# A change to a kernel

A Trainium2 kernel in raw Bass. Each change is traced through the code before it is run; then its result is given, and at the end why.

## The reference

~~~python
import numpy as np
import jax
import jax.numpy as jnp
def _softmax(x, axis=-1):
    return jax.nn.softmax(x, axis=axis)
def _gelu(x):
    return jax.nn.gelu(x, approximate=True)
def _silu(x):
    return jax.nn.silu(x)
def _sigmoid(x):
    return jax.nn.sigmoid(x)
def _layernorm(x, axis=-1, eps=1e-05):
    m = jnp.mean(x, axis=axis, keepdims=True)
    v = jnp.var(x, axis=axis, keepdims=True)
    return (x - m) / jnp.sqrt(v + eps)
def _scatter_add(tgt, idx, src, axis=0):
    return tgt.at[idx].add(src)
def _segment_sum(src, seg, n):
    return jax.ops.segment_sum(src, seg, n)
kernel_name = 'mk_sandwich_d1_jaxref_r4_e9ebc0'
def setup_inputs(seed: int=0):
    np.random.seed(seed)
    _w = jnp.asarray
    def _L0_attn_setup():
        import jax, jax.numpy as jnp
        import numpy as np
        B, S, HIDDEN = (2, 512, 1024)
        TP = 2
        PART = HIDDEN // TP
        NUM_HEADS = 16 // TP
        HEAD_DIM = PART // NUM_HEADS
        MASKED_BIAS = -10000.0
        key = jax.random.key(seed)
        k_x, k_wq, k_bq, k_wo, k_bo = jax.random.split(key, 5)
        x = jax.random.normal(k_x, (B, S, HIDDEN), dtype=jnp.float32)
        w_qkv = jax.random.normal(k_wq, (3 * PART, HIDDEN), dtype=jnp.float32) * 0.02
        b_qkv = jax.random.normal(k_bq, (3 * PART,), dtype=jnp.float32) * 0.02
        w_o = jax.random.normal(k_wo, (HIDDEN, PART), dtype=jnp.float32) * 0.02
        b_o = jax.random.normal(k_bo, (HIDDEN,), dtype=jnp.float32) * 0.02
        return {'x': x, 'w_qkv': w_qkv, 'b_qkv': b_qkv, 'w_o': w_o, 'b_o': b_o}
    _L0_attn_in = _L0_attn_setup()
    def _L0_ffn_setup():
        import jax, jax.numpy as jnp
        import numpy as np
        RANKS = (8, 16, 32, 64)
        TOPK = 1
        SCALING = 1.0 / 4
        key = jax.random.key(seed)
        ks = jax.random.split(key, 7)
        D_IN, D_OUT, MAX_R, N_RANKS = (1024, 1024, 64, len(RANKS))
        B_, S_ = (4, 512)
        return {'hidden_states': jax.random.normal(ks[0], (B_, S_, D_IN), jnp.float32), 'W': jax.random.normal(ks[1], (D_OUT, D_IN), jnp.float32) * 0.02, 'b': jax.random.normal(ks[2], (D_OUT,), jnp.float32) * 0.02, 'A': jax.random.normal(ks[3], (MAX_R, D_IN), jnp.float32) * 0.02, 'B': jnp.zeros((D_OUT, MAX_R), jnp.float32) + jax.random.normal(ks[4], (D_OUT, MAX_R), jnp.float32) * 0.02, 'gate_w': jax.random.normal(ks[5], (N_RANKS, D_IN), jnp.float32) * 0.02, 'gate_b': jax.random.normal(ks[6], (N_RANKS,), jnp.float32) * 0.02}
    _L0_ffn_in = _L0_ffn_setup()
    _d = {'L0_attn_x': _L0_attn_in['x'], 'L0_attn_w_qkv': _L0_attn_in['w_qkv'], 'L0_attn_b_qkv': _L0_attn_in['b_qkv'], 'L0_attn_w_o': _L0_attn_in['w_o'], 'L0_attn_b_o': _L0_attn_in['b_o'], 'L0_ffn_W': _L0_ffn_in['W'], 'L0_ffn_b': _L0_ffn_in['b'], 'L0_ffn_A': _L0_ffn_in['A'], 'L0_ffn_B': _L0_ffn_in['B'], 'L0_ffn_gate_w': _L0_ffn_in['gate_w'], 'L0_ffn_gate_b': _L0_ffn_in['gate_b']}
    _x0 = _d['L0_attn_x']
    _d['L0_attn_x'] = jax.random.normal(jax.random.fold_in(jax.random.key(seed), 1), (8, 512, 1024), dtype=_x0.dtype)
    del _x0
    return _d
def reference(L0_attn_x, L0_attn_w_qkv, L0_attn_b_qkv, L0_attn_w_o, L0_attn_b_o, L0_ffn_W, L0_ffn_b, L0_ffn_A, L0_ffn_B, L0_ffn_gate_w, L0_ffn_gate_b):
    def _L0_attn_ref(x, w_qkv, b_qkv, w_o, b_o):
        import jax, jax.numpy as jnp
        import numpy as np
        B, S, HIDDEN = (2, 512, 1024)
        TP = 2
        PART = HIDDEN // TP
        NUM_HEADS = 16 // TP
        HEAD_DIM = PART // NUM_HEADS
        MASKED_BIAS = -10000.0
        b, s, _ = x.shape
        qkv = x @ w_qkv.T + b_qkv
        q, k, v = jnp.split(qkv, 3, axis=-1)
        def to_heads(a):
            return a.reshape(b, s, NUM_HEADS, HEAD_DIM).transpose(0, 2, 1, 3)
        q, k, v = (to_heads(q), to_heads(k), to_heads(v))
        scores = jnp.einsum('bhfc,bhtc->bhft', k, q)
        causal = jnp.triu(jnp.ones((s, s), dtype=bool))
        scores = jnp.where(causal[None, None], scores, MASKED_BIAS)
        attn = jax.nn.softmax(scores, axis=-2)
        vals = jnp.einsum('bhft,bhfc->bhtc', attn, v)
        vals = vals.transpose(0, 2, 1, 3).reshape(b, s, PART)
        out = vals @ w_o.T + b_o
        return out
    def _L0_ffn_ref(hidden_states, W, b, A, B, gate_w, gate_b):
        import jax, jax.numpy as jnp
        import numpy as np
        RANKS = (8, 16, 32, 64)
        TOPK = 1
        SCALING = 1.0 / 4
        bsz, seq, d_in = hidden_states.shape
        out = jnp.einsum('bsd,od->bso', hidden_states, W) + b
        x = hidden_states.reshape(-1, d_in)
        scores = x @ gate_w.T + gate_b
        probs = jax.nn.softmax(scores, axis=-1)
        routing_weights, selected = jax.lax.top_k(probs, TOPK)
        routing_weights = routing_weights / jnp.sum(routing_weights, axis=-1, keepdims=True)
        lora_outputs = jnp.stack([x @ A[:r, :].T @ B[:, :r].T for r in RANKS], axis=1)
        sel = jnp.take_along_axis(lora_outputs, selected[:, :, None], axis=1)
        final = jnp.sum(sel * routing_weights[:, :, None], axis=1)
        return out + final.reshape(bsz, seq, -1)
    x = L0_attn_x
    x = x + _layernorm(_L0_attn_ref(_layernorm(x, axis=-1), L0_attn_w_qkv, L0_attn_b_qkv, L0_attn_w_o, L0_attn_b_o), axis=-1)
    x = x + _layernorm(_L0_ffn_ref(_layernorm(x, axis=-1), L0_ffn_W, L0_ffn_b, L0_ffn_A, L0_ffn_B, L0_ffn_gate_w, L0_ffn_gate_b), axis=-1)
    return x
_drawn_inputs = setup_inputs
def setup_inputs(seed=0):
    import zlib
    import numpy as np
    out = dict(_drawn_inputs(seed))
    spreads = {}
    factors = {'L0_ffn_b': 3.238, 'L0_ffn_gate_b': 22.242}
    for name, (base, spread) in spreads.items():
        noise = np.random.default_rng([zlib.crc32(name.encode()), seed]).standard_normal(out[name].shape)
        drawn = base * np.exp(spread * noise) if base else spread * noise
        out[name] = jnp.asarray(drawn.astype(out[name].dtype))
    for name, factor in factors.items():
        out[name] = (out[name] * factor).astype(out[name].dtype)
    return out
~~~

## The kernel

This version passes the check below. Parts that the changes do not touch are left out, as marked.

~~~python
from collections import namedtuple
from contextlib import ExitStack
import concourse.bass as bass
from concourse import mybir
ALU = mybir.AluOpType
ACT = mybir.ActivationFunctionType
AX = mybir.AxisListType
F32 = mybir.dt.float32
F32R = mybir.dt.float32r
U32 = mybir.dt.uint32
P = 128
EPS = 1e-5
MASKED = -10000.0
Programs = namedtuple("Programs", "sync gpsimd vector scalar tensor last_weights last_values", defaults=(None, None))
class Constants:
    def __init__(self, nc, ctx, NG, S):
        def sb(name, shape, dt):
            return ctx.enter_context(nc.sbuf_tensor(name, shape, dt))
        self.ident = sb("ident", [P, P], F32)
# ... lines 20 to 22 left out
        self.vt = sb("vt", [P, S], F32)
class Output:
    AHEAD = 4
    def __init__(self, nc, ctx, whole, S, D, PART, R, NAG):
        def sb(name, shape, dt, c=ctx):
            return c.enter_context(nc.sbuf_tensor(name, shape, dt))
        def sem(name):
            return whole.enter_context(nc.semaphore(name))
        KD, KV = D // P, PART // P
# ... lines 32 to 49 left out
        small = sb("small", [P, 2 * KD * (2 * PART + S) - used], F32)
# ... lines 51 to 56 left out
        self.floats = 2 * KV * D + 6 * PART + 2 * KD * (2 * PART + S) + 6 * D
# ... lines 58 to 94 left out
def attention_phase(nc, whole, x, wqkvT, bqk, bv, valsT, wl_late, vals_stored, ps_o, C, W, woT, bo, wagT, BT, gb):
    NB, S, D = x.shape
    E = wqkvT.shape[1]
    PART = E // 3
    HD = 64
    NH = PART // HD
    NPAIR = NH // 2
    KD = D // P
    NT = S // P
    assert NT == 4 and NH == 8 and S == 512
# ... lines 105 to 107 left out
    PT_BLOCKS = [(i, j, PT_OFF[j] + (i - j) * P) for j in range(NT) for i in range(j, NT)]
# ... lines 109 to 138 left out
    with ExitStack() as ctx:
        def sb(name, shape, dt, c=ctx):
            return c.enter_context(nc.sbuf_tensor(name, shape, dt))
        def sem(name):
            return whole.enter_context(nc.semaphore(name))
        wh_v = sb("wh_v", [P, KD, PART], F32R)
        wl_v = sb("wl_v", [P, KEPT, PART], F32R)
        with ExitStack() as shared:
            x3 = sb("x3", [P, 2, PART], F32, shared)
        wl_v_late = sb("wl_v_late", [P, KD - KEPT, PART], F32R)
        xs = sb("xs", [P, 3, D], F32)
        wh = sb("wh", [P, KD, 2 * PART], F32R)
        wl = sb("wl", [P, KD, 2 * PART], F32R)
        xTh = sb("xTh", [P, KD, S], F32R)
        xTl = sb("xTl", [P, KD, S], F32R)
        kst, qst = [], []
        for i in range(2):
            kst.append(sb(f"kst{i}", [P, 2, 2, S], F32R))
            qst.append(sb(f"qst{i}", [P, 2, S], F32R))
        RAW = 5
        with ExitStack() as early:
            raw = sb("raw", [P, RAW, 2 * PART], F32, early)
        v = sb("v", [P, NT, NH, 2 * HD], F32R)
# ... lines 162 to 169 left out
        stats = sb("stats", [P, NT, 12], F32)
        mv = sb("mv", [P, NT, 2], F32)
        var_eps = sb("var_eps", [P, NT], F32)
        rstd = sb("rstd", [P, NT], F32)
        nmean = sb("nmean", [P, NT], F32)
# ... lines 175 to 184 left out
        ps_s = ctx.enter_context(nc.psum_tensor("ps_s", [P, 3 * 512], F32))
        ps_j = [ps_o[:, i, :] for i in range(2)]
        ps_t = [ctx.enter_context(nc.psum_tensor(f"ps_t{i}", [P, 512], F32)) for i in range(2)]
        ps_v = ctx.enter_context(nc.psum_tensor("ps_v", [P, 512], F32))
        x_landed = [sem(f"x_landed{i}") for i in range(NT)]
# ... lines 190 to 192 left out
        w_hi = sem("w_hi")
# ... lines 194 to 205 left out
        x0_hi = sem("x0_hi")
# ... lines 207 to 212 left out
        x_lo_dve = sem("x_lo_dve")
        x_lo_pool = sem("x_lo_pool")
        wl_back = sem("wl_back")
        k_full = sem("k_full")
        k_high = sem("k_high")
        k_low = sem("k_low")
        q_full = sem("q_full")
# ... lines 220 to 238 left out
        vlo_done = sem("vlo_done")
        vals_ready = sem("vals_ready")
        next_landed = [sem(f"next_landed{n}") for n in range(len(W.chunks))]
        next_hi = sem("next_hi")
        next_lo, next_lo_pool = W.next_lo, W.next_lo_pool
        def blocks(first, *steps):
            whole_room = PT[:, :]
            return bass.AP(tensor=whole_room.tensor, offset=first * P,
                           ap=[whole_room.ap[0], *([step * P, count] for step, count in steps), [1, P]])
        HIGH_ROWS = [blocks(HIGH_AT[0], (1, 4)), blocks(0, (1, 4)), blocks(0, (HIGH_AT[2], 2), (W_STEP, 2)),
                     blocks(0, (W_STEP, 4))]
        LOW_ROWS = [PT[:, LOW_AT * P + PT_OFF[j]:LOW_AT * P + PT_OFF[j] + (NT - j) * P] for j in range(NT)]
        P32 = HIGH_AT[2] + W_STEP
        HIGH_GROUPS = [blocks(HIGH_AT[0], (1, 4)), blocks(HIGH_AT[1], (1, 4)), blocks(P32, (HIGH_AT[3] - P32, 2))]
        LOW_GROUPS = [PT[:, LOW_AT * P + o:LOW_AT * P + o + n] for o, n in PT_GROUP]
        W_SPREAD = blocks(0, (W_STEP, 3))
        W_DIAGONAL = PT[:, DIAGONAL_AT * P:(DIAGONAL_AT + 3) * P]
        xf = x.rearrange("b s d -> (b s) d")
        vf = valsT.rearrange("b c t -> (b c) t")
        ident, mhalf, eps, vt = C.ident, C.mhalf, C.eps, C.vt
        W_CHUNKS = [[k] for k in range(KD)] + [[k, k + 1] for k in range(0, KD, 2)]
        def wh_chunk(n):
            ks = W_CHUNKS[n]
            return wh[:, ks[0], :] if len(ks) == 1 else wh_v[:, ks[0]:ks[0] + 2, :]
        def wl_chunk(n):
            ks = W_CHUNKS[n]
            if len(ks) == 1:
                return wl[:, ks[0], :]
            return wl_v[:, ks[0]:ks[0] + 2, :] if ks[0] < KEPT else wl_v_late[:, :, :]
        def wl_values(k):
            return wl_v[:, k, :] if k < KEPT else wl_v_late[:, k - KEPT, :]
        def raw_chunk(n):
            return raw[:, n % RAW, :] if n < KD else raw[:, n % RAW, :].rearrange("p (k c) -> p k c", k=2)
        def x_half(t, b, g):
            cols = slice(g * PART, (g + 1) * PART)
            if t < 3:
                return xs[:, t, cols]
            return x3[:, g, :]
        def x_tile(t, b):
            if t < 3:
                return xs[:, t, :].rearrange("p (g c) -> p g c", g=2)
            return x3[:, :, :]
        def x_turned(t, b, g):
            return x_half(t, b, g).rearrange("p (k t) -> p k t", k=4)
# ... lines 283 to 289 stand in the diff
        def k_bank(p, b):
            return ps_t[0] if p == 1 and isinstance(b, int) and b == 0 else ps_j[0]
        def turned(h, place):
            half = TURNED.get(h, [None] * 3)[place]
            return [] if half is None else [half]
        def between(table, h, part, b):
            return [(kind, p, b + ahead, ks) for kind, p, ahead, ks in table[h][part]]
        def sync(sp):
            def load_x(t, b):
                sp.dma_start(x_tile(t, b), xf[bass.ds(b * S + t * P, P), :].rearrange("p (g c) -> p g c", g=2))\
                    .then_inc(x_landed[t], 16)
            def dup_k(p, b):
                sp.wait_ge(k_low, 4 * b + p + 1)
                sp.dma_start(kst[p % 2][HD:P, 0, :, :].bitcast(F32), kst[p % 2][0:HD, 0, :, :].bitcast(F32)).then_inc(k_dup[p % 2], 16)
                sp.dma_start(kst[p % 2][0:HD, 1, :, :].bitcast(F32), kst[p % 2][HD:P, 1, :, :].bitcast(F32)).then_inc(k_dup[p % 2], 16)
            def store_vals(h, b):
                sp.wait_ge(vals_ready, 1 + 8 * b + h + 1)
                sp.dma_start(vf[bass.ds(b * PART + h * HD, HD), :], vt[0:HD, :]).then_inc(vals_stored, 16)
            def load_next(n):
                what, k, raw_place, _, _ = W.chunks[n]
                if what == "B":
                    for half in range(2):
                        sp.dma_start(raw_place[half * W.R:(half + 1) * W.R, :], BT[:, :]).then_inc(next_landed[n], 16)
                else:
                    source = woT if what == "wo" else wagT
                    sp.dma_start(raw_place, source[k * P:(k + 1) * P, :]).then_inc(next_landed[n], 16)
            def load_vals(n):
                sp.dma_start(W.vraw[:, n % 2, :, :], vals_tile(valsT, 0, n)).then_inc(W.v_landed[n % 2], 16)
            def body(b):
                sp.wait_ge(k_full, 4 * b + 1)
                for t in range(3):
                    load_x(t, b + 1)
                for h in range(SLOTS):
                    if h == 2:
                        sp.wait_ge(v_full, 4 * b + 4)
                        load_x(3, b + 1)
                    if h in (3, 5):
                        dup_k((h + 1) // 2, b)
                    if h in (7, 9):
                        dup_k((h - 7) // 2, b + 1)
                    if h >= 2:
                        store_vals(h - 2, b)
                    if h == 6:
                        sp.wait_ge(k_full, 4 * b + 5)
                        sp.dma_start(wl_v_late[:, :, :].bitcast(F32), wl_late[:, :, :]).then_inc(wl_back, 16)
            def last_body(b):
# ... lines 336 to 350 left out
                sp.wait_ge(q_full, 4 * b + 4)
# ... lines 352 to 372 left out
            def load_w(n):
# ... lines 374 to 378 left out
                if len(ks) == 1:
                    source = wqkvT[ks[0] * P:(ks[0] + 1) * P, 0:2 * PART]
                else:
                    source = wqkvT[ks[0] * P:(ks[0] + 2) * P, 2 * PART:3 * PART].rearrange("(k p) c -> p k c", p=P)
# ... lines 383 to 399 left out
        def gpsimd(pool):
# ... lines 401 to 424 left out
            def diagonal(h, b):
# ... lines 426 to 428 left out
                pool.tensor_tensor(W_DIAGONAL.rearrange("p (i t) -> p i t", i=3),
                                   ident[:, :].unsqueeze(1).to_broadcast([P, 3, P]),
                                   wn[:, q, 0:3].unsqueeze(2).to_broadcast([P, 3, P]), ALU.mult).then_inc(d_ready, 1)
            def normalise(h, b):
                H, q = 8 * b + h, h % 2
                for i in range(NT):
# ... lines 435 to 437 left out
            def split_x(g, b, tiles):
                for t in tiles:
                    if g == 0 or t == 1:
                        pool.wait_ge(x_hi_act, 6 * b + 4 * g + t - 5)
                    else:
                        pool.wait_ge(q_full, 4 * b)
                        pool.wait_ge(x_raw, 8 * b - 6 + 2 * t)
                        pool.tensor_tensor(hold[:, 1 + t:2 + t], mone[0:1, :], mone[0:1, :], ALU.mult)
                        pool.tensor_scalar(x_place(xTh, t, g), x_turned(t, b, g), 1.0, 1.0, ALU.mult, ALU.mult)\
                            .then_inc(x_hi_pool, 1)
                        pool.wait_ge(x_hi_pool, 2 * b + t - 3)
                    pool.tensor_tensor(x_place(xTl, t, g), x_turned(t, b, g), x_place(xTh, t, g).bitcast(F32),
# ... lines 450 to 463 left out
            def next_low(n):
                _, _, raw_place, hi, lo = W.chunks[n]
# ... lines 466 to 475 left out
            def tile_residual(n):
                pool.wait_ge(W.x_landed[0], 16 * (n + 1))
                for half in range(2):
                    pool.wait_ge(W.z_done, 2 + 2 * n + half + 1)
                    cols = slice(PART * half, PART * half + PART)
                    pool.tensor_tensor(W.x1[n][:, cols], W.xs[0][:, cols], W.z[:, cols], ALU.add).then_inc(W.x1_done, 1)
            def last_body(b):
                turns = ((W.z_done, 2), (W.zf_done, 2), (W.out_done, 2), (W.x2_full, 2), (W.x1_done, 2),
                         (W.out_stored[0], 16), (W.out_stored[1], 16), (W.f_done, 3))
                for at, (done, turn) in enumerate(turns):
                    pool.memset(hold[:, 5 + at:6 + at], 0.0).then_inc(done, turn)
# ... lines 487 to 505 left out
            pool.memset(ident[:, :], 0.0).then_inc(consts, 1)
# ... lines 507 to 512 left out
            for i in range(NT):
                pool.memset(cnt[:, i:i + 1], float(S - (i + 1) * P)).then_inc(consts, 1)
# ... lines 515 to 522 left out
            pool.affine_select(out=ident[:, :], in_=ident[:, :], compare_op=ALU.not_equal, fill=1.0, base=0,
# ... lines 524 to 526 left out
            for t in range(NT):
                layernorm(t, 0)
            pool.wait_ge(w_hi, 1)
# ... lines 530 to 533 left out
        def vector(dve):
# ... lines 535 to 543 left out
            def x0_low(t):
                for g in range(2):
                    dve.wait_ge(x0_hi, 2 * t + g + 1)
                    dve.tensor_tensor(x_place(xTl, t, g), x0_bank(t, g)[:, :].rearrange("p (k t) -> p k t", k=4),
                                      x_place(xTh, t, g).bitcast(F32), ALU.subtract).then_inc(x_lo_dve, 1)
# ... lines 549 to 551 left out
            def x_low(g, b):
                for t in ((2, 3) if g == 0 else (0,)):
                    dve.wait_ge(x_hi_act, 6 * b + 4 * g + t - 5)
                    dve.tensor_tensor(x_place(xTl, t, g), x_turned(t, b, g), x_place(xTh, t, g).bitcast(F32),
                                      ALU.subtract).then_inc(x_lo_dve, 1)
            def p_lo(h, g, b):
                n = PT_GROUP[g][1] // P
                dve.wait_ge(t_hi, 3 * (8 * b + h) + g + 1)
                dve.tensor_tensor(LOW_GROUPS[g].rearrange("p (n c) -> p n c", n=n),
                                  ps_t[g % 2][:, 0:n * P].rearrange("p (n c) -> p n c", n=n),
                                  HIGH_GROUPS[g].bitcast(F32), ALU.subtract).then_inc(t_lo, 1)
            def q_lo(p, b):
                dve.wait_ge(q_high, 4 * b + p + 1)
                for s in range(2):
                    own, other = (slice(0, HD), slice(HD, P)) if s == 0 else (slice(HD, P), slice(0, HD))
                    last = dve.scalar_tensor_tensor(
                        out=qst[p % 2][other, s, :], in0=ps_j[1][own, :], scalar=bqk_s[own, p:p + 1],
# ... lines 569 to 579 left out
            def v_lo(t, b):
                dve.wait_ge(v_high, 4 * b + t + 1)
                dve.tensor_tensor(v[:, t, :, HD:2 * HD], ps_j[t % 2][:, :].rearrange("p (h c) -> p h c", h=NH),
                                  v[:, t, :, 0:HD].bitcast(F32), ALU.subtract).then_inc(v_low, 1)
            def scores_max(h, b):
# ... lines 585 to 589 left out
                diag = ps_s[:, 384:1536].rearrange("p (i c) -> p i c", c=384)[:, :, 0:P]
                dve.copy_predicated(diag, m.unsqueeze(1).to_broadcast([P, 3, P]),
                                    masked[:, :].unsqueeze(1).to_broadcast([P, 3, P])).then_inc(mask_done, 1)
                dve.copy_predicated(ps_s[:, 896:1024], m, masked[:, :].to_broadcast([P, P])).then_inc(mask_done, 1)
                dve.wait_ge(mask_done, 2 * H + 2)
                for i in range(NT):
                    last = dve.tensor_reduce(nm[:, q, i:i + 1], ps_s[:, S_OFF[i]:S_OFF[i] + (i + 1) * P],
# ... lines 597 to 603 left out
            def vals_sum(h, b):
# ... lines 605 to 607 left out
                dve.scalar_tensor_tensor(out=vt[0:HD, :], in0=ps_v[0:HD, :], scalar=bv_s[:, h:h + 1],
                                         in1=vt[HD:P, :], op0=ALU.add, op1=ALU.add).then_inc(vals_ready, 1)
            def next_low(n):
                _, _, raw_place, hi, lo = W.chunks[n]
# ... lines 612 to 617 left out
            def tile_out(n, half, statistics=True):
                cols = slice(PART * half, PART * half + PART)
# ... lines 620 to 622 left out
                dve.tensor_tensor(W.y[n][:, cols], ps_j[half][:, :], W.bo_s[:, cols], ALU.add).then_inc(W.y_done, 1)
# ... lines 624 to 630 left out
            def tile_statistics(n):
                for half in range(2):
                    dve.wait_ge(W.x1_done, 2 + 2 * n + half + 1)
                    dve.bn_stats(W.stats[1][:, 6 * half:6 * half + 6], W.x1[n][:, PART * half:PART * half + PART])
                dve.drain()
                dve.bn_aggr(W.mv[4], W.stats[1]).then_inc(W.mv_ready[1], 1)
            def product_statistics(n):
                for half in range(2):
                    dve.bn_stats(W.stats[0][:, 6 * half:6 * half + 6], W.y[n][:, PART * half:PART * half + PART])
                dve.drain()
                dve.bn_aggr(W.mv[n], W.stats[0]).then_inc(W.mv_ready[0], 1)
            def tile_low():
                for g in range(2):
                    dve.wait_ge(W.x2_hi, g + 1)
                    dve.tensor_tensor(W.x2Tl[0][:, 4 * g:4 * g + 4, :],
                                      ps_s[:, 512 * g:512 * g + 512].rearrange("p (k t) -> p k t", k=4),
                                      W.x2Th[0][:, 4 * g:4 * g + 4, :].bitcast(F32), ALU.subtract).then_inc(W.x2_lo, 1)
            def lows(h, part, b):
                for kind, p, row, ks in between(BETWEEN, h, part, b):
                    if ks is not FIRST:
                        {"q": q_lo, "k": k_lo, "v": v_lo}[kind](p, row)
# ... lines 652 to 767 left out
            def split_w(n):
                dve.wait_ge(w_hi, n + 1)
# ... lines 770 to 774 left out
            for t in range(NT):
# ... lines 776 to 789 left out
        def scalar(act):
# ... lines 791 to 795 left out
            def x0_high(t):
                for g in range(2):
                    act.wait_ge(x0_full, 2 * t + g + 1)
                    act.activation(x_place(xTh, t, g), x0_bank(t, g)[:, :].rearrange("p (k t) -> p k t", k=4), ACT.Copy)\
                        .then_inc(x0_hi, 1)
# ... lines 801 to 803 left out
            def x_high(g, b):
                if g == 0:
                    act.wait_ge(x_read, b)
                else:
                    act.wait_ge(q_full, 4 * b)
                for t in range(4 if g == 0 else 2):
                    act.wait_ge(x_raw, 8 * b - 7 + 2 * t + g)
                    act.activation(x_place(xTh, t, g), x_turned(t, b, g), ACT.Copy).then_inc(x_hi_act, 1)
            def p_hi(h, g, b):
                n = PT_GROUP[g][1] // P
                act.wait_ge(t_full[g % 2], 2 * (8 * b + h) + g // 2 + 1)
                act.activation(HIGH_GROUPS[g], ps_t[g % 2][:, 0:n * P].rearrange("p (n c) -> p n c", n=n), ACT.Copy)\
                    .then_inc(t_hi, 1)
            def masked_spread(h, b):
                act.wait_ge(t_full[1], 2 * (8 * b + h) + 2)
                act.activation(W_SPREAD, ps_t[1][:, 0:3 * P].rearrange("p (n c) -> p n c", n=3), ACT.Copy)\
                    .then_inc(wt_ready, 1)
            def q_hi(p, b):
                act.wait_ge(q_full, 4 * b + p + 1)
                for s in range(2):
                    own = slice(0, HD) if s == 0 else slice(HD, P)
                    last = act.activation(qst[p % 2][own, s, :], ps_j[1][own, :], ACT.Identity,
                                          bias=bqk_s[own, p:p + 1])
                last.then_inc(q_high, 1)
            def k_hi(p, b):
                act.wait_ge(k_full, 4 * b + p + 1)
# ... lines 830 to 834 left out
            def v_hi(t, b):
                act.wait_ge(v_full, 4 * b + t + 1)
                act.activation(v[:, t, :, 0:HD], ps_j[t % 2][:, :].rearrange("p (h c) -> p h c", h=NH), ACT.Copy)\
                    .then_inc(v_high, 1)
            def exps(h, b):
# ... lines 840 to 842 left out
                for i in range(NT):
                    n = (i + 1) * P
                    last = act.activation(pr[:, q, S_OFF[i]:S_OFF[i] + n], ps_s[:, S_OFF[i]:S_OFF[i] + n], ACT.Exp,
                                          bias=nm[:, q, i:i + 1], accum_out=acc[:, q, i:i + 1])
                last.then_inc(exp_done, 1)
            def vals_lo_part(h, b):
# ... lines 849 to 851 left out
                act.activation(vt[HD:P, :], ps_v[HD:P, :], ACT.Copy).then_inc(vlo_done, 1)
            def next_high(n):
                what, _, raw_place, hi, _ = W.chunks[n]
# ... lines 855 to 861 left out
            def tile_norm(out_, in_, c, row, done, n=0):
# ... lines 863 to 865 left out
                for half in range(2):
                    cols = slice(PART * half, PART * half + PART)
                    act.activation(out_[:, cols], in_[:, cols], ACT.Identity, scale=W.rstd[row], bias=W.shift[row])\
                        .then_inc(done, 1)
            def tile_high():
                for g in range(2):
                    act.wait_ge(W.x2_full, 2 + g + 1)
                    act.activation(W.x2Th[0][:, 4 * g:4 * g + 4, :],
                                   ps_s[:, 512 * g:512 * g + 512].rearrange("p (k t) -> p k t", k=4), ACT.Copy)\
                        .then_inc(W.x2_hi, 1)
            def highs(h, part, b):
                for kind, p, row, ks in between(BETWEEN, h, part, b):
                    if ks is not FIRST:
                        {"q": q_hi, "k": k_hi, "v": v_hi}[kind](p, row)
# ... lines 880 to 991 left out
            def split_w(n):
                act.wait_ge(w_landed[n % RAW], 16 * (n // RAW + 1))
                act.activation(wh_chunk(n), raw_chunk(n), ACT.Copy).then_inc(w_hi, 1)
            normalise_x0()
            x0_high(0)
            x0_high(1)
            split_w(0)
            x0_high(2)
            x0_high(3)
            for n in range(1, KD + 2):
                split_w(n)
            act.wait_ge(bias_landed, 32)
            act.wait_ge(consts, 15)
            k_hi(0, 0)
            q_hi(0, 0)
            for n in range(KD + 2, len(W_CHUNKS)):
                split_w(n)
            k_hi(1, 0)
            q_hi(1, 0)
            with act.Fori(0, NB - 1) as b:
                body(b)
            last_body(NB - 1)
        def values(pe, h, b):
            H = 8 * b + h
            pe.wait_ge(t_lo, 3 * H + 3)
            pe.wait_ge(wt_ready, 1 + H + 1)
            if h == 0:
                pe.wait_ge(v_low, 4 * b + 4)
            pe.wait_ge(vals_ready, 1 + H)
            for j in range(NT):
                pe.matmul(ps_v[:, :], v[:, j, h, :], HIGH_ROWS[j], start=(j == 0), stop=False, skip_group_check=True)
                last = pe.matmul(ps_v[:, j * P:], v[:, j, h, :], LOW_ROWS[j], start=False, stop=(j == NT - 1),
                                 skip_group_check=True)
            last.then_inc(pv_done, 1)
        def masked_weights(pe, h, b):
            H = 8 * b + h
            pe.wait_ge(d_ready, H + 1)
            pe.wait_ge(t_lo, 3 * H + 2)
            pe.matmul(ps_t[1][:, 0:3 * P], ones[:, 0:1].to_broadcast([P, P]), W_DIAGONAL,
                      start=True, stop=True).then_inc(t_full[1], 1)
        def last_weights(pe):
            masked_weights(pe, NH - 1, NB - 1)
        def last_values(pe):
            values(pe, NH - 1, NB - 1)
        def tensor(pe):
            def transpose_x0(t):
                if t > 0:
                    pe.wait_ge(xn_ready, t + 1)
# ... lines 1040 to 1047 stand in the diff
                    last.then_inc(x0_full, 1)
            def transpose_x(t, g, b):
                pe.wait_ge(xn_ready, 4 * b + t + 1)
                if (t, g) == (0, 0):
                    pe.wait_ge(v_low, 4 * b)
                elif (t, g) == (1, 0):
                    pe.wait_ge(k_low, 4 * b - 1)
                elif (t, g) == (2, 1):
                    pe.wait_ge(q_low, 4 * b - 1)
                else:
                    pe.wait_ge(x_raw, 8 * b - 8 + 2 * t + g)
                    if (t, g) == (2, 0):
                        pe.wait_ge(exp_done, 8 * b - 4)
                for k in range(4):
                    last = pe.transpose(x_bank(t, g)[:, k * P:(k + 1) * P], x_half(t, b, g)[:, k * P:(k + 1) * P],
                                        ident[:, :])
                last.then_inc(x_full, 1)
            def bank_free(kind, p, b, last):
                if kind == "k":
                    if p == 3 and not last:
                        pe.wait_ge(x_raw, 8 * b + 4)
                    elif p == 2:
                        pe.wait_ge(v_low, 4 * b + 3)
                    else:
                        pe.wait_ge(k_low, 4 * b + p)
                elif p == 2 and not last:
                    pe.wait_ge(x_raw, 8 * b + 2)
                elif p == 2:
                    pe.wait_ge(v_low, 4 * b + 4)
                elif p == 3 and not last:
                    pe.wait_ge(x_raw, 8 * b + 8)
                else:
                    pe.wait_ge(q_low, 4 * b + p)
            def project(kind, p, b, ks, last=False):
                ps = k_bank(p, b) if kind == "k" else ps_j[1]
                first = isinstance(b, int) and b == 0 and p < 2
                if 0 in ks and not (first and (kind, p) != ("q", 1)):
                    bank_free(kind, p, b, last)
                c = (kind == "k") * PART + p * P
                if (kind, p) == ("k", 0) and not first:
                    if ks[0] in (0, 4):
                        pe.wait_ge(x_hi_act, 6 * b - (2 if ks[0] == 0 else 0))
                    if ks[0] == 4:
                        pe.wait_ge(x_hi_pool, 2 * b)
                    for w, xT in ((wh, xTh), (wl, xTh), (wh, xTl)):
                        if xT is xTl and ks[0] in (0, 4):
                            pe.wait_ge(x_lo_dve, 8 + 3 * b - (1 if ks[0] == 0 else 0))
                            pe.wait_ge(x_lo_pool, 5 * b - (3 if ks[0] == 0 else 0))
                        for k in ks:
                            done = pe.matmul(ps[:, :], w[:, k, c:c + P], xT[:, k, :],
                                             start=(k == 0 and w is wh and xT is xTh),
                                             stop=(k == KD - 1 and xT is xTl), skip_group_check=True)
                else:
                    for k in ks:
                        for w, xT in ((wh, xTh), (wh, xTl), (wl, xTh)):
                            done = pe.matmul(ps[:, :], w[:, k, c:c + P], xT[:, k, :],
                                             start=(k == 0 and w is wh and xT is xTh), stop=(k == KD - 1 and w is wl),
                                             skip_group_check=True)
                if KD - 1 in ks:
# ... lines 1107 to 1116 stand in the diff
                elif t == 0:
                    pe.wait_ge(wl_back, 16 * b + 16)
                    pe.wait_ge(k_low, 4 * b + 2)
                elif t == 1:
                    pe.wait_ge(q_low, 4 * b + 2)
                else:
                    pe.wait_ge(v_low, 4 * b + t - 1)
                for k in ks:
                    w_high = wh_v[:, k, :]
                    for xT, w in ((xTh, w_high), (xTh, wl_values(k)), (xTl, w_high)):
                        done = pe.matmul(ps_j[t % 2][:, :], xT[:, k, t * P:(t + 1) * P], w,
                                         start=(k == 0 and xT is xTh and w is w_high), stop=(k == KD - 1 and xT is xTl))
                if KD - 1 in ks:
                    done.then_inc(v_full, 1)
            def scores(h, b, behind=False):
                H, p, s = 8 * b + h, h // 2, h % 2
                if h % 2 == 0:
                    pe.wait_ge(q_low, 4 * b + p + 1)
                    pe.wait_ge(k_dup[p % 2], 32 * (2 * b + p // 2 + 1))
                if h > 0:
                    pe.wait_ge(exp_done, H)
                if behind:
                    pe.wait_ge(x_raw, 8 * b + 5)
                for i in range(NT):
                    for part in range(2):
                        last = pe.matmul(ps_s[:, S_OFF[i]:S_OFF[i] + (i + 1) * P],
                                         qst[p % 2][:, s, i * P:(i + 1) * P],
                                         kst[p % 2][:, s, part, 0:(i + 1) * P],
                                         start=(part == 0), stop=(part == 1), skip_group_check=True)
                last.then_inc(s_done, 1)
            def transpose_p(h, g, b):
                H = 8 * b + h
                if g == 0:
                    pe.wait_ge(p_ready, H + 1)
                    if h > 0:
                        pe.wait_ge(t_lo, 3 * H)
                elif g == 1:
                    pe.wait_ge(wt_ready, 1 + H)
                else:
                    pe.wait_ge(t_lo, 3 * H + 1)
                o, n = PT_GROUP[g]
                for i, j, at in PT_BLOCKS:
                    if o <= at < o + n:
                        last = pe.transpose(ps_t[g % 2][:, at - o:at - o + P],
                                            pr[:, h % 2, S_OFF[i] + j * P:S_OFF[i] + (j + 1) * P], ident[:, :])
                last.then_inc(t_full[g % 2], 1)
            def tile_product(n, half, ks):
# ... lines 1164 to 1170 left out
                for k in ks:
                    for a, w in ((W.vh, W.woh), (W.vh, W.wol), (W.vl, W.woh)):
                        done = pe.matmul(ps_j[half][:, :], a[:, n % 2, k, :], w[:, k, PART * half:PART * half + PART],
                                         start=(k == 0 and a is W.vh and w is W.woh), stop=(k == W.KV - 1 and a is W.vl))
                if ks[-1] == W.KV - 1:
                    done.then_inc(W.o_full, 1)
            def transpose_tile():
                pe.wait_ge(exp_done, 8 * NB)
                for g in range(2):
                    pe.wait_ge(W.x2n_ready, g + 1)
                    for k in range(4):
                        done = pe.transpose(ps_s[:, 512 * g + k * P:512 * g + (k + 1) * P],
                                            W.x2n[:, (4 * g + k) * P:(4 * g + k + 1) * P], ident[:, :])
                    done.then_inc(W.x2_full, 1)
            def step(kind, p, row, ks, last):
                if kind == "v":
                    project_v(p, row, ks)
                else:
                    project(kind, p, row, ks, last)
            def steps(h, part, b, last=False):
                items = between(BETWEEN_LAST if last else BETWEEN, h, part, b)
                if part == 0 and h >= 2 and len(items) == 1:
                    kind, p, row, ks = items[0]
                    items = [(kind, p, row, ks[:len(ks) // 2]), (kind, p, row, ks[len(ks) // 2:])]
                for n, (kind, p, row, ks) in enumerate(items):
                    step(kind, p, row, ks, last)
# ... lines 1197 to 1208 left out
                    turns(h, 0, b)
                    if h >= 2:
                        values(pe, h - 2, b)
                    if 1 <= h <= NH:
                        transpose_p(h - 1, 0, b)
                        transpose_p(h - 1, 1, b)
                    turns(h, 1, b)
                    steps(h, 1, b)
                    turns(h, 2, b)
                    if h + 1 in AHEAD:
                        scores(h + 1, b)
                    if 1 <= h <= NH:
                        transpose_p(h - 1, 2, b)
            def last_body(b):
                whole, first, second = range(W.KV), range(W.KV // 2), range(W.KV // 2, W.KV)
                scores(0, b)
                for h in range(NH):
                    if h < 5:
                        steps(h, 0, b, True)
                    else:
                        tile_product(h - 5, 1, first)
                        masked_weights(pe, h - 2, b)
                        tile_product(h - 5, 1, second)
                    if h >= 2:
                        values(pe, h - 2, b)
                    if h >= 1:
                        transpose_p(h - 1, 0, b)
                        transpose_p(h - 1, 1, b)
                    if h < 4:
                        steps(h, 1, b, True)
                    else:
                        tile_product(h - 4, 0, whole)
                    if h + 1 < NH:
                        scores(h + 1, b)
                    if h >= 1:
                        transpose_p(h - 1, 2, b)
                tile_product(3, 1, whole[:1])
                masked_weights(pe, NH - 2, b)
                tile_product(3, 1, whole[1:3])
                values(pe, NH - 2, b)
                transpose_tile()
                transpose_p(NH - 1, 0, b)
                transpose_p(NH - 1, 1, b)
# ... lines 1252 to 1273 stand in the diff
            with pe.Fori(0, NB - 1) as b:
                body(b)
            last_body(NB - 1)
        return Programs(sync, gpsimd, vector, scalar, tensor, last_weights, last_values)
def output_phase(nc, whole, x, valsT, vals_stored, ps_o, C, W, bf, out):
    NB, S, D = x.shape
    PART = valsT.shape[1]
    R = W.R
    RANKS = (8, 16, 32, 64)
    NG = len(RANKS)
    NAG = W.wagh.shape[2]
    GW = NAG // 3
    assert 3 * GW == NAG and GW <= 512 and 2 * GW < D
    U0 = D - 2 * GW
    G0 = U0 + R
    BANK_COLS = [(0, GW), (GW, 2 * GW), (2 * GW, D)]
    BANK_ORDER = (2, 0, 1)
    KD = D // P
    KV = PART // P
    H = 512
    LAST_PIECES = [(0, H), (H, H + H // 2), (H + H // 2, D)]
    with ExitStack() as ctx:
        def sb(name, shape, dt, c=ctx):
            return c.enter_context(nc.sbuf_tensor(name, shape, dt))
        def sem(name):
            return whole.enter_context(nc.semaphore(name))
        sb("weights_room", [P, W.floats], F32)
        wagh, wagl, woh, wol, Bh, Bl = W.wagh, W.wagl, W.woh, W.wol, W.Bh, W.Bl
        vraw, vh, vl, bo_s, z, x2n = W.vraw, W.vh, W.vl, W.bo_s, W.z, W.x2n
        stats, mv, var_eps, rstd, shift = W.stats, W.mv, W.var_eps, W.rstd, W.shift
        ident, mhalf, eps, keep = C.ident, C.mhalf, C.eps, C.keep
        y = [sb("y4", [P, D], F32), *W.y[1:], sb("y3", [P, D], F32)]
        xs = W.xs + [sb("xt1", [P, D], F32)]
        x1 = W.x1 + [sb(f"x1_{i}", [P, D], F32) for i in range(2, 4)]
        x2Th = W.x2Th + [sb("x2Th1", [P, KD, P], F32R)]
        x2Tl = W.x2Tl + [sb("x2Tl1", [P, KD, P], F32R)]
        bf_s = sb("bf_s", [P, D], F32)
        gb_s = W.gb_s
        scores = sb("scores", [P, NG], F32)
        pmax = sb("pmax", [P, 2], F32)
        tmax = sb("tmax", [P, 2], F32)
        bank_stats = sb("bank_stats", [P, 18], F32)
        um = sb("um", [P, R], F32)
# ... lines 1317 to 1341 left out
        def sync(sp):
            def load_v(b, i):
                sp.dma_start(vraw[:, i % 2, :, :], vals_tile(valsT, b, i)).then_inc(v_landed[i % 2], 16)
            def load_x(b, i):
                sp.dma_start(xs[(i + 1) % 2][:, :], xf[bass.ds(b * S + i * P, P), :])\
                    .then_inc(x_landed[(i + 1) % 2], 16)
            def body(b, left):
                for i in range(4):
# ... lines 1350 to 1355 left out
                    if i + 1 < left:
                        sp.wait_ge(out_done, 2 + 2 * (4 * b + i + 1))
                        sp.dma_start(outf[bass.ds(b * S + i * P, P), :], x1[i % 4][:, :]).then_inc(out_stored[i % 2], 16)
                        continue
                    for piece, (lo, hi) in enumerate(LAST_PIECES):
                        sp.wait_ge(out_done, 2 + 2 * (4 * b + i) + piece + 1)
                        sp.dma_start(outf[bass.ds(b * S + i * P, P), lo:hi], x1[i % 4][:, lo:hi])\
# ... lines 1363 to 1589 left out
        def tensor(pe, last_weights, last_values):
            def attention_product(b, i):
                n = 4 * b + i
                pe.wait_ge(v_ready, n + 1)
                for half in range(2):
                    pe.wait_ge(y_done, 2 * n - 1 + half)
                    cols = slice(H * half, H * half + H)
                    for k in range(KV):
                        for a, w in ((vh, woh), (vh, wol), (vl, woh)):
                            last = pe.matmul(ps_o[:, half, :], a[:, i % 2, k, :], w[:, k, cols],
                                             start=(k == 0 and a is vh and w is woh), stop=(k == KV - 1 and a is vl))
                    last.then_inc(o_full, 1)
            def transpose_x2(n):
                for g in range(2):
                    pe.wait_ge(x2n_ready, 2 * n + g + 1)
                    pe.wait_ge(x2_lo, 2 * n - 1 + g)
                    for k in range(4):
                        last = pe.transpose(ps_x[:, g, k * P:(k + 1) * P], x2n[:, (4 * g + k) * P:(4 * g + k + 1) * P],
                                            ident[:, :])
                    last.then_inc(x2_full, 1)
            LOW_READY = {4: 1, 5: 2, 6: 3}
            def low_rank(banks):
                for g in banks:
                    lo, hi = BANK_COLS[g]
                    for Bp in (Bh, Bl):
                        last = pe.matmul(ps_f[:, g, 0:hi - lo], uT[:, :], Bp[:, lo:hi], start=False,
                                         stop=(Bp is Bl), skip_group_check=True)
                    last.then_inc(f_full, 1)
            def ffn(b, i, last_tiles, first=False):
# ... lines 1619 to 1622 left out
                for m, g in enumerate(BANK_ORDER):
                    cols = slice(GW * g, GW * g + GW)
                    pe.wait_ge(f_done, 3 * n + m + 1)
                    for k in range(KD):
# ... lines 1627 to 1630 left out
                        for a, w in ((xh, wagh), (xh, wagl), (xl, wagh)):
                            last = pe.matmul(ps_f[:, g, 0:GW], a[:, k, :], w[:, k, cols],
                                             start=(k == 0 and a is xh and w is wagh), stop=False,
                                             skip_group_check=True)
                        if first and g == 2 and k == 1:
                            last_weights(pe)
                        if first and g == 2 and k == KD // 2:
                            last_values(pe)
                        if g == 1 and k == (0 if last_tiles else KD - 3):
                            pe.wait_ge(us_ready, n + 1)
                            pe.transpose(ps_u[:, 0:P], us[:, :], ident[:, :]).then_inc(ut_full, 1)
# ... lines 1642 to 1656 left out
            def body(b, last, first=False):
                for i in range(4):
                    ffn(b, i, last, first and i == 0)
# ... lines 1660 to 1666 left out
def build(nc, valsT, wl_late, out, x, wqkvT, bqk, bv, woT, bo, wagT, bf, gb, BT):
    with ExitStack() as whole:
        C = Constants(nc, whole, gb.shape[0], x.shape[1])
# ... lines 1670 to 1672 left out
        ps_o = whole.enter_context(nc.psum_tensor("ps_o", [P, 2, 512], F32))
        attention = attention_phase(nc, whole, x, wqkvT, bqk, bv, valsT, wl_late, vals_stored, ps_o, C, W, woT, bo, wagT, BT,
                                    gb)
        output = output_phase(nc, whole, x, valsT, vals_stored, ps_o, C, W, bf, out)
        block = whole.enter_context(nc.Block())
        @block.sync
        def _(sp):
# ... lines 1680 to 1682 left out
        def _(pool):
# ... lines 1684 to 1686 left out
        def _(dve):
# ... lines 1688 to 1690 left out
        def _(act):
# ... lines 1692 to 1694 left out
        def _(pe):
            attention.tensor(pe)
            output.tensor(pe, attention.last_weights, attention.last_values)
def kernel(L0_attn_x, L0_attn_w_qkv, L0_attn_b_qkv, L0_attn_w_o, L0_attn_b_o, L0_ffn_W, L0_ffn_b, L0_ffn_A,
# ... lines 1699 to 1719 left out
    aps = {k: nc.dram_tensor(f"in_{k}", a.shape, mybir.dt.from_np(a.dtype), kind="ExternalInput").ap()
           for k, a in arrays.items()}
    valsT = nc.dram_tensor("valsT", (x.shape[0], part, x.shape[1]), F32, kind="Internal").ap()
    wl_late = nc.dram_tensor("wl_late", (P, 2, part), F32, kind="Internal").ap()
    out = nc.dram_tensor("out", x.shape, F32, kind="ExternalOutput").ap()
# ... lines 1725 to 1727 left out
~~~

## The check

Each version is built for the chip and then run in the instruction-level simulator with its race detector on. The run must end, and the outputs must be finite and agree with the reference within bounds. A version can fail by a data race, a semaphore race, a deadlock, NaN or inf, wrong values, a read of memory that it has not written, or a refusal by the build. The simulator fills memory that was never written with NaN and refuses most reads of bytes that still belong to an earlier tile.

## Change 1, to the kernel above

~~~diff
--- before.py
+++ after.py
@@ -283,7 +283,9 @@
         def x_place(xT, t, g):
             return xT[:, 4 * g:4 * g + 4, t * P:(t + 1) * P]
         def x0_bank(t, g):
-            return (ps_t if t % 2 else ps_j)[g]
+            if t == 1:
+                return ps_v if g else ps_s[:, 1024:1536]
+            return ps_t[g] if t == 2 else ps_s[:, 512 * g:512 * g + 512]
         X_BANK = {(0, 0): 1, (0, 1): 1, (1, 0): 0, (1, 1): 0, (2, 1): 1, (3, 0): 1, (3, 1): 1}
         def x_bank(t, g):
             return ps_s[:, 0:512] if (t, g) == (2, 0) else ps_j[X_BANK[t, g]]
@@ -1040,8 +1042,8 @@
                 for g in range(2):
                     if t == 0:
                         pe.wait_ge(x0_first, g + 1)
-                    if t >= 2:
-                        pe.wait_ge(x_lo_dve, 2 * t + g - 3)
+                    if t == 3:
+                        pe.wait_ge(x_lo_dve, g + 1)
                     for k in range(4):
                         last = pe.transpose(x0_bank(t, g)[:, k * P:(k + 1) * P], x_half(t, 0, g)[:, k * P:(k + 1) * P],
                                             ident[:, :])
@@ -1107,10 +1109,14 @@
                     done.then_inc(k_full if kind == "k" else q_full, 1)
                 elif KD // 2 - 1 in ks and (kind, p) == ("q", 3):
                     done.then_inc(x_read, 1)
-            def first_chunk(w, xT):
-                for c, ps in ((PART, ps_j[0]), (0, ps_j[1])):
-                    pe.matmul(ps[:, :], w[:, 0, c:c + P], xT[:, 0, :], start=(w is wh and xT is xTh), stop=False,
-                              skip_group_check=True)
+            def chunk(k, w, xT, first=0, last=S):
+                for kind, ps in (("k", ps_j[0]), ("q", ps_j[1])):
+                    c = (kind == "k") * PART
+                    done = pe.matmul(ps[:, first:last], w[:, k, c:c + P], xT[:, k, first:last],
+                                     start=(k == 0 and w is wh and xT is xTh), stop=(k == KD - 1 and w is wl),
+                                     skip_group_check=True)
+                    if k == KD - 1 and w is wl:
+                        done.then_inc(k_full if kind == "k" else q_full, 1)
             def project_v(t, b, ks):
                 if 0 not in ks:
                     pass
@@ -1252,22 +1258,28 @@
                 tile_product(3, 1, whole[3:])
                 transpose_p(NH - 1, 2, b)
             pe.wait_ge(consts, 15)
-            for t in range(NT):
+            for t in range(NT - 1):
                 transpose_x0(t)
-            for _ in range(12):
-                pe.transpose(ps_s[:, 0:P], ident[:, :], ident[:, :])
-            pe.wait_ge(x_lo_dve, 2 * NT - 2)
+            pe.wait_ge(x0_hi, 4)
+            pe.wait_ge(w_hi, 1)
+            chunk(0, wh, xTh, 0, 2 * P)
+            pe.wait_ge(x_lo_dve, 4)
+            chunk(0, wh, xTl, 0, 2 * P)
+            transpose_x0(NT - 1)
+            for _ in range(8):
+                pe.transpose(ps_v[:, 0:P], ident[:, :], ident[:, :])
             pe.wait_ge(x0_hi, 2 * NT)
-            pe.wait_ge(w_hi, 1)
-            first_chunk(wh, xTh)
+            chunk(0, wh, xTh, 2 * P, S)
             pe.wait_ge(w0_lo, 1)
-            first_chunk(wl, xTh)
+            chunk(0, wl, xTh)
             pe.wait_ge(x_lo_dve, 2 * NT)
-            first_chunk(wh, xTl)
+            chunk(0, wh, xTl, 2 * P, S)
             for k in range(1, KD):
+                pe.wait_ge(w_hi, k + 1)
+                chunk(k, wh, xTh)
+                chunk(k, wh, xTl)
                 pe.wait_ge(w_ready, k)
-                for kind in ("k", "q"):
-                    project(kind, 0, 0, range(k, k + 1))
+                chunk(k, wl, xTh)
             project("k", 1, 0, WHOLE)
             project("q", 1, 0, WHOLE)
             pe.wait_ge(w_ready, len(W_CHUNKS) - 1)
~~~

### Trace

1. The diff, hunk by hunk.
 - `x0_bank`: the start-up banks move from `ps_j`/`ps_t` to `ps_s[:, 0:1024]` for t=0 and t=3, `ps_s[:, 1024:1536]` and `ps_v` for t=1, and `ps_t` for t=2.
 - `transpose_x0`: the wait on `x_lo_dve` now applies to t=3 only, with value g+1.
 - `first_chunk` becomes `chunk(k, w, xT, first, last)`, which writes a column range of `ps_j[0]` and `ps_j[1]` and increments `k_full`/`q_full` at k=7 with wl.
 - Start-up of `tensor`: three tiles are turned, chunk 0 runs for columns 0:256, tile 3 is turned, eight warm-up transposes go to `ps_v`, chunk 0 runs for columns 256:512, then `wl`, then the rest. The k loop uses `w_hi` and `w_ready`.

2. Bank forms and indexing. `ps_s` is `[P, 3*512]` F32, so each 512-column slice is one 2 KiB bank: t=0 takes banks 0 and 1, t=1 takes bank 2 and `ps_v`. The users write `x0_bank(t, g)[:, ...]` and `.rearrange("p (k t) -> p k t", k=4)`. Each slice has 512 columns, as `ps_j`, itself a slice of `ps_o`, had. The shapes agree.

3. Does turning tile 3 overwrite tile 0 before its readers finish? t=3 waits `x_lo_dve >= g+1`, and `x0_low` adds one per (t, g) after `dve.wait_ge(x0_hi, 2*t+g+1)`. The PE has in fact already waited for 4 before that call. At 4, tiles 0 and 1 are read by both ACT (`x0_hi` precedes each subtract) and DVE. The DVE's loop around `x0_low` is partly left out, but four increments gated in turn on `x0_hi` fit tiles 0 and 1. The overwrite is ordered.

4. Do the warm-up transposes disturb `ps_v`? It held t=1, g=1, whose subtract is the fourth increment of `x_lo_dve`. The PE waits for 4 first, and the next use of `ps_v` is in `values`, much later on the same engine. Nothing reads the warm-up data. This closes.

5. Can the new order stop for ever? The ACT runs `x0_high(0)`, `x0_high(1)`, `split_w(0)`, then `x0_high(2)`, `x0_high(3)`. The PE waits `x0_hi` 4 and `w_hi` 1 after turning tiles 0 to 2. Neither needs tile 3. `x_lo_dve` 4 needs only tiles 0 and 1. Then tile 3 is turned, `x0_hi` reaches 8, and the later waits follow. On the printed lines no cycle appears.

6. Are the operands of the early chunk ready? `chunk(0, wh, xTh, 0, 2*P)` reads `xTh[:, 0, 0:256]`, tiles 0 and 1 of k=0, both written by `x0_hi` 4. `wh[:, 0, :]` is written by `split_w(0)`, giving `w_hi` 1. The xTl part waits `x_lo_dve` 4. These accesses are ordered. `ps_j` has no start-up reader any more, since `x0_bank` no longer names it.

7. The flags of chunk 0. The line is `start=(k == 0 and w is wh and xT is xTh)`. It does not depend on `first`. Calls in order, for `ps_j[0]` (and likewise `ps_j[1]`):
 - (wh, xTh, 0:256): start=True.
 - (wh, xTl, 0:256): start=False, adds.
 - (wh, xTh, 256:512): start=True again.
 - (wl, xTh, 0:512): start=False.
 - (wh, xTl, 256:512): start=False.
 Then k=1 to 7, all start=False over 0:512.

8. What does the second start do to columns 0:256? The Trainium skill's page on PSUM states that a `first_mm` matmul clears the written-bits, not the data, over the whole 2 KiB bank of its output on the quadrants written, whichever bytes it writes. M is 128, so all four quadrants are covered. `ps_o` is `[P, 2, 512]` F32, so each half is exactly one bank. Columns 256:512 then have their bits set; columns 0:256 still hold the partial sum with bits clear.

9. The next matmul there is `chunk(0, wl, xTh)` over 0:512 with start=False. Where the bit is set it adds (256:512). Where it is clear it overwrites (0:256). The sum wh·xTh + wh·xTl of k=0 for tokens 0 to 255 is lost and replaced by the small wl·xTh term. The following k=1..7 matmuls add on top of that. No later line restores it: the loop is `range(1, KD)`. The same page states that such a clear gives wrong numbers and no error, and the simulator follows the bits. The matmuls pass `skip_group_check=True`, so the group check is off for them.

10. How large is the loss? One of eight contraction chunks is missing from k and q of pair p=0, heads 0 and 1, tokens 0 to 255 of batch 0. With x normalised and weights at 0.02, a q element has a spread near 0.02·32 = 0.64, and the missing chunk about 0.02·sqrt(128) = 0.23, near a third of it. A score over 64 channels has a spread near 3.3, so it shifts by order one. Softmax weights of two heads out of eight change plainly, and the layer norm after attention keeps the change at output scale. Rounding-level bounds would not cover it. Everything stays finite: the lost terms are omitted, and no unwritten byte is read.

11. The k loop. For k=1 the waits are `w_hi` 2, then `w_ready` 1 before `wl[:, 1, :]`. `w_hi` is incremented only by the ACT's `split_w` in the printed lines, in n order, so k+1 covers `wh[:, k, :]`. `w_ready` k is the previous loop's value. At k=7 with wl, `stop` is true and `k_full` and `q_full` each rise by one, as `project` gave with p=0. `x_read` belongs to ("q", 3) and is unaffected.

12. Later users of the moved banks. `project("k", 1, 0, WHOLE)` uses `ps_t[0]`, which held t=2, g=0. The PE has waited `x_lo_dve` 8, so its readers are done. `scores` writes `ps_s` after the same wait. Both are ordered.

13. Weighing. The waits around the moved banks hold on the printed lines, and no cycle or unwritten read appears. The repeated start in step 7 acts on every schedule, because the PE issues these matmuls in program order. The forecast is finite but wrong values, from queries and keys of the first 256 tokens in batch 0.

Verdict before the run: it gives wrong values (chance of passing: 4 in 100).

### Result

The version gave wrong values.

~~~text
output 0 (8, 512, 1024): relative error 7.760e-02 (under 2e-2 is asked for); farthest at (0, 68, 193): 1.4196860790252686 for -2.8546934127807617
~~~

## Trying a fix

Step 7 found the fault, and steps 8 and 9 its effect: the second `start` in `chunk` at `first` = 256. The farthest element, (0, 68, 193), fits: batch 0 and token 68 lie in columns 0:256. Only the call with `first` = 0 may start the bank.

~~~diff
--- before.py
+++ after.py
@@ -1114,5 +1114,5 @@
                     c = (kind == "k") * PART
                     done = pe.matmul(ps[:, first:last], w[:, k, c:c + P], xT[:, k, first:last],
-                                     start=(k == 0 and w is wh and xT is xTh), stop=(k == KD - 1 and w is wl),
+                                     start=(k == 0 and first == 0 and w is wh and xT is xTh), stop=(k == KD - 1 and w is wl),
                                      skip_group_check=True)
                     if k == KD - 1 and w is wl:
~~~

The first call clears the written-bits of the whole bank, so the first matmul on columns 256:512 overwrites there without its own start, and columns 0:256 keep their sum. Nothing else writes `ps_j` between the two calls: tile 3 goes to `ps_s` and the warm-up to `ps_v`. No wait or count changes. The remaining risk is a second fault in left-out start-up lines that wrong values did not reveal; it seems small. Chance of passing: 93 in 100.

The patched version passed the check.

The run confirms the cure: each bank now starts once, and the order and early chunk of the change stay, with no overlap given up. It is a run in the simulator; no run on a chip is shown. The forecast's "Nothing else writes `ps_j` between the two calls" is false: `chunk(0, wh, xTl, 0, 2 * P)` writes it there, harmlessly, in columns 0:256 only.

## Why change 1 failed

The rule is that the start flag belongs to a bank and its quadrants, not to a column range: by the PSUM page of the Trainium skill a starting matmul clears the written-bits of the whole 2 KiB bank. Before the change `first_chunk` started each bank once, over its full width. A chip would be harmed too: the page reports this clear as measured on trn2, with wrong numbers and no error.

The trace in hindsight. The forecast of wrong values was right, and steps 7 to 9 decided it. Step 10's estimate is borne out in kind: the error lies above the 2e-2 bound. Step 3 rested on the left-out loop around `x0_low`; the patched version keeps the same waits and banks, so in that run the check raised no objection to them. Step 11 rested on the printed `split_w` for `w_hi` and on left-out lines for `w_ready`, with the same support. Step 6's "no start-up reader any more" is too wide: it holds for the turned tiles, but `q_hi(0, 0)` still reads `ps_j[1]` in the ACT's start-up, after its wait on `q_full`, so the forecast is not touched.

To carry over. When accumulating matmuls on different column ranges share one PSUM bank, check that none carries the start flag while a sum in other columns of that bank and the quadrants it writes is still to be added to, since the next non-starting matmul on those columns then overwrites their partial sum.
